# Two transformer layers with masked attention and routed expert feed-forward blocks

A Trainium2 kernel in raw Bass, and a series of changes to it. Each change is traced through the code, then its result is given.

The kernel runs eight batches through a first layer of attention and top-two expert routing, then through 40 expert slots of 128 rows, then through a second layer with one picked expert per batch. Each engine has its own instruction stream: sync issues most transfers, the tensor engine fills PSUM banks, the scalar and vector engines evacuate them, and GPSIMD does masks, sums and indirect transfers. Semaphores carry every order between streams, with most counts computed from the batch `b`, the unit number `i` or the slot `s`. The `Work` class pairs two banks with one `filled` and one `copied` semaphore each. In the slot phase the buffers `xg`, `xgT`, `gate`, `hid`, `hidT` and `yo` are used in two halves, each reused every second slot.

## The inputs

The reference program's inputs, by name, type and shape:

~~~text
x: float32 [8, 256, 256]
ctx_1024: float32 [8, 256, 256]
_lenS2: int32 [8]
mask_Bx1x1xS2_if1: int32 [8, 1, 1, 256]
L0_attn_proj_q: float32 [8, 256, 128]
L0_attn_proj_k: float32 [256, 128]
L0_attn_proj_v: float32 [256, 128]
L0_attn_proj_o: float32 [8, 256, 128]
L0_xattn_W: float32 [256, 256]
L0_xattn_b: float32 [256]
L0_ffn_ln1_w: float32 [256]
L0_ffn_ln2_w: float32 [256]
L0_ffn_wq: float32 [256, 256]
L0_ffn_wk: float32 [256, 256]
L0_ffn_wv: float32 [256, 256]
L0_ffn_wo: float32 [256, 256]
L0_ffn_gate_w: float32 [8, 256]
L0_ffn_w1: float32 [8, 512, 256]
L0_ffn_w2: float32 [8, 256, 512]
L0_ffn_w3: float32 [8, 512, 256]
L1_attn_a: float32 [256]
L1_attn_b: float32 [256]
L1_attn_w_out: float32 [256, 256]
L1_attn_b_out: float32 [256]
L1_xattn_Wv: float32 [256, 256]
L1_xattn_bv: float32 [256]
L1_xattn_Wk: float32 [256, 256]
L1_xattn_bk: float32 [256]
L1_xattn_Wq: float32 [256, 256]
L1_xattn_bq: float32 [256]
L1_xattn_Wo: float32 [256, 256]
L1_xattn_bo: float32 [256]
L1_ffn_Wr: float32 [256, 8]
L1_ffn_br: float32 [8]
L1_ffn_W1: float32 [8, 256, 1024]
L1_ffn_b1: float32 [8, 1024]
L1_ffn_W2: float32 [8, 1024, 256]
L1_ffn_b2: float32 [8, 256]
~~~

## The kernel

This version passes the check below. Parts that the changes do not touch are left out, as marked.

~~~python
from contextlib import ExitStack
import concourse.bass as bass
from concourse import mybir
F32 = mybir.dt.float32
I32 = mybir.dt.int32
U32 = mybir.dt.uint32
ALU = mybir.AluOpType
ACT = mybir.ActivationFunctionType
AX = mybir.AxisListType
P = 128
B = 8
S = 256
D = 256
T2 = S // P
D2 = D // P
H0 = 8
HM = 16
HD = D // HM
E = 8
F0 = 512
FT0 = F0 // P
F1 = 1024
FT1 = F1 // P
TOK = B * S
REG = TOK + P
SLOTS = 2 * TOK // P + E
EPS = 1e-5
NEG0 = -1e13
NEG1 = -1e20
U_A = H0 + 1 + HM
U_C = HM
SQ0 = float(D) ** 0.5
SQM = float(HD) ** 0.5
BIG = 3e38
def build(nc, A, out):
    with ExitStack() as ctx:
        def sb(name, shape, dt=F32):
            return ctx.enter_context(nc.sbuf_tensor("s_" + name, shape, dt))
        def sem(name):
            return ctx.enter_context(nc.semaphore(name))
        rows_d = nc.dram_tensor("rows_by_expert", [E * REG, D], F32, kind="Internal").ap()
        y_d = nc.dram_tensor("expert_out", [SLOTS * P, D], F32, kind="Internal").ap()
        hx_d = nc.dram_tensor("residual", [B, P, T2 * D], F32, kind="Internal").ap()
        bank = [ctx.enter_context(nc.psum_tensor(f"bank{i}", [P, 2, 256], F32)) for i in range(8)]
        sc_ps = bank[0:2]
        pt_ps = bank[2:4]
        W_BANK = (bank[4], bank[7])
        F_BANK = (bank[5], bank[6])
# ... lines 49 to 91 left out
        def act_tile(name):
            return sb(name, [P, 2, 256])
# ... lines 94 to 96 left out
        QT = sb("QT", [P, H0, S])
        OT = sb("OT", [P, H0, S])
        KT = sb("KT", [P, S])
        V = sb("V", [P, T2, P])
# ... lines 101 to 130 left out
            def __init__(self, name):
                self.st = sb(name + "_st", [P, T2, 6])
                self.mv = sb(name + "_mv", [P, T2, 2])
                self.ve = sb(name + "_ve", [P, T2])
                self.rstd = sb(name + "_rstd", [P, T2])
                self.stats, self.mean, self.var, self.root = (
                    sem(name + s) for s in ("_stats", "_mean", "_var", "_root"))
# ... lines 138 to 176 left out
        ymul = sb("ymul", [P, B * T2, 2, E])
        xg = [x[:, 0, :], x[:, 1, :]]
        xgT = [tT[:, 0, :].rearrange("p (t n) -> p t n", t=2), tT[:, 1, :].rearrange("p (t n) -> p t n", t=2)]
        gate = [QTm[:].rearrange("p a b -> p (a b)"), KTe[:].rearrange("p a b -> p (a b)")]
        hid = [KTo[:].rearrange("p a b -> p (a b)"), Vm[:].rearrange("p a b -> p (a b)")]
        hidT = [On[:].rearrange("p a b -> p (a b)").rearrange("p (f n) -> p f n", n=P),
                h[:].rearrange("p a b -> p (a b)").rearrange("p (f n) -> p f n", n=P)]
        yo = [nT[:, 0, :], nT[:, 1, :]]
        msum = sb("msum", [P, D2])
        lr = sb("lr", [1, E])
        lmx = sb("lmx", [1, 8])
        lmi = sb("lmi", [1, 8], U32)
        x3, x3T, yT, x4, x4T, x5, x5T = x1, tT, nT, x2, xT, h, n2
        qF, kFe, kFo, vF = QTm, KTe, KTo, Vm
        rF, xF = wqm, wkm
        const_in = sem("const_in")
        w0_in = sem("w0_in")
        wA_in = sem("wA_in")
        wM_in = sem("wM_in")
        wC_in = sem("wC_in")
        consts = sem("consts")
        cv = sem("cv")
        xT_in = sem("xT_in")
        x_in = sem("x_in")
        cT_in = sem("cT_in")
        w_filled = [sem("w_filled0"), sem("w_filled1")]
# ... lines 203 to 214 left out
        x2_ok = sem("x2_ok")
        route_pos = sem("route_pos")
        n1_ok = sem("n1_ok")
        xb_ok = sem("xb_ok")
# ... lines 219 to 224 left out
        rt = sem("rt")
        cnt_ok = sem("cnt_ok")
        dl_ok = sem("dl_ok")
        el_ok = sem("el_ok")
        pos_ok = sem("pos_ok")
        scattered = sem("scattered")
        plan = sem("plan")
        padded = sem("padded")
        zeroed = sem("zeroed")
        xg_in = [sem("xg_in0"), sem("xg_in1")]
        b_x = sem("b_x")
        b_xs = sem("b_xs")
        b_h = sem("b_h")
        b_gate = sem("b_gate")
        b_hid = sem("b_hid")
        b_t = sem("b_t")
        b_ts = sem("b_ts")
        b_y = sem("b_y")
        b_ys = sem("b_ys")
        y_out = [sem("y_out0"), sem("y_out1")]
        gi = sem("gi")
        yk_in = sem("yk_in")
        hx_in = sem("hx_in")
        comb1 = sem("comb1")
        comb = sem("comb")
        c_r = sem("c_r")
        x3_ok = sem("x3_ok")
        scan_ok = sem("scan_ok")
        x4_ok = sem("x4_ok")
# ... lines 254 to 262 left out
        out_done = sem("out_done")
        def need(eng, s, n):
            if isinstance(n, int) and n <= 0:
                return
            eng.wait_ge(s, n)
        def apart(eng):
            eng.nop(nofuse=True)
        class Work:
            def __init__(self, banks, filled, copied, per, base):
                self.banks, self.filled, self.copied, self.per, self.base = banks, filled, copied, per, base
            def ps(self, i):
                return self.banks[i % 2]
            def n(self, b, i):
                return b * self.per[i % 2] + (self.base[i % 2] + i // 2)
            def free(self, eng, b, i):
                need(eng, self.copied[i % 2], self.n(b, i))
            def full(self, eng, b, i):
                need(eng, self.filled[i % 2], self.n(b, i) + 1)
            def out(self, eng, b, i):
                need(eng, self.copied[i % 2], self.n(b, i) + 1)
            def fill(self, ins, i):
                ins.then_inc(self.filled[i % 2], 1)
            def copy(self, ins, i):
                ins.then_inc(self.copied[i % 2], 1)
        (CTXW, ATTN0, X1T, XATT, N1T, QM, KM, VM, OM, OMT, PROJ, N2T, LOGIT, RANK) = range(8, 22)
        WA = Work(W_BANK, w_filled, w_copied, (11, 11), (0, 0))
        FA = Work(F_BANK, f_filled, f_copied, (3, 2), (0, 0))
        (K1, V1, X3T, SSM, X4T, Q1, O1, O1T, PROJ1, X5T, ROUTE) = range(11)
        WC = Work(W_BANK, w_filled, w_copied, (6, 5), (11 * B, 11 * B))
        FC = Work(F_BANK, f_filled, f_copied, (3, 2), (3 * B, 2 * B))
        U0 = U_A * B
        block = ctx.enter_context(nc.Block())
        @block.sync
        def _(sp):
            for t, name in ((wq0, "wq0"), (wk0, "wk0"), (wv0, "wv0")):
                sp.dma_start(t[:], A[name]).then_inc(w0_in, 16)
            sp.dma_start(xT[:], A["xT"][0]).then_inc(xT_in, 16)
            sp.dma_start(cT[:], A["cT"][0]).then_inc(cT_in, 16)
            sp.dma_start(x[:], A["x"][0]).then_inc(x_in, 16)
            sp.dma_start(lens_i[:], A["lens"].partition_broadcast(P)).then_inc(const_in, 16)
            sp.dma_start(bx[:], A["bx"].partition_broadcast(P)).then_inc(const_in, 16)
            sp.dma_start(ln2w[:], A["ln2w"].partition_broadcast(P)).then_inc(const_in, 16)
            sp.dma_start(bv1[:], A["bv1"].partition_broadcast(P)).then_inc(const_in, 16)
            for t, name in ((ln1w, "ln1w"), (av, "a"), (bvec, "b"), (bq1, "bq1"), (bk1, "bk1"), (br1, "br1"),
                            (wr, "wr")):
                sp.dma_start(t[:], A[name]).then_inc(const_in, 16)
            for t, name in ((wo0, "wo0"), (wx, "wx"), (wqm, "wqm"), (wkm, "wkm"), (wvm, "wvm"), (wom, "wom"),
                            (wg, "wg")):
                sp.dma_start(t[:], A[name]).then_inc(wA_in, 16)
            def loads(b, last):
                for t, name in ((w1, "w1"), (w3, "w3"), (w2, "w2")):
                    sp.dma_start(t[:, bass.ds(b, 1)].rearrange("p e a n -> p (e a n)"),
                                 A[name][bass.ds(b, 1)].rearrange("e p a n -> p (e a n)")).then_inc(wM_in, 16)
                if not last:
                    FA.full(sp, b, 4)
                    sp.dma_start(xT[:], A["xT"][bass.ds(b + 1, 1)].rearrange("e p a n -> p (e a) n")).then_inc(xT_in, 16)
                    WA.out(sp, b, ATTN0)
                    sp.dma_start(x[:], A["x"][bass.ds(b + 1, 1)].rearrange("e p a n -> p (e a) n")).then_inc(x_in, 16)
                    sp.wait_ge(scores, U_A * b + H0 + 1)
                    sp.dma_start(cT[:], A["cT"][bass.ds(b + 1, 1)].rearrange("e p a n -> p (e a) n")).then_inc(cT_in, 16)
                sp.wait_ge(hx_ok, b + 1)
                sp.dma_start(hx_d[bass.ds(b, 1)].rearrange("e p n -> p (e n)"),
                             xb[:].rearrange("p a b -> p (a b)")).then_inc(hx_out, 16)
            loads(0, False)
            with sp.Fori(1, B - 1) as b:
                loads(b, False)
            loads(B - 1, True)
            WA.full(sp, B - 1, RANK)
            for t, name in ((wq1, "wq1"), (wk1, "wk1"), (wv1, "wv1"), (wo1, "wo1")):
                sp.dma_start(t, A[name]).then_inc(wC_in, 16)
            sp.dma_start(wout[:], A["wout"]).then_inc(wC_in, 16)
            sp.wait_ge(n2_ok, B)
            sp.dma_start(bout[:], A["bout"].partition_broadcast(P)).then_inc(wC_in, 16)
            sp.dma_start(bo1[:], A["bo1"].partition_broadcast(P)).then_inc(wC_in, 16)
            sp.wait_ge(plan, 14)
            sp.wait_ge(padded, 16 * E)
            sp.wait_ge(scattered, 64 * B)
            def slot_load(t, p, first):
                s = 2 * t + p
                if not first:
                    sp.wait_ge(b_x, s - 1)
                apart(sp)
                row = sp.value_load(slot_r[0:1, bass.ds(s, 1)], min_val=0, max_val=E * REG - P)
                sp.dma_start(xg[p], rows_d[bass.ds(row, P)]).then_inc(xg_in[p], 16)
            def slot_store(t, p):
                s = 2 * t + p
                sp.wait_ge(b_ys, s + 1)
                sp.dma_start(y_d[bass.ds(s * P, P)], yo[p]).then_inc(y_out[p], 16)
            for p in range(2):
                slot_load(0, p, True)
            with sp.Fori(0, SLOTS // 2 - 1) as t:
                for p in range(2):
                    slot_load(t + 1, p, False)
                    slot_store(t, p)
            for p in range(2):
                slot_store(SLOTS // 2 - 1, p)
            for p in range(2):
                sp.wait_ge(y_out[p], 16 * (SLOTS // 2))
            sp.wait_ge(hx_out, 16 * B)
            def loads_c(b, first):
                if not first:
                    sp.wait_ge(comb, b)
                    WC.full(sp, b - 1, V1)
                sp.dma_start(x[:], hx_d[bass.ds(b, 1)].rearrange("e p n -> p (e n)")).then_inc(hx_in, 16)
                sp.dma_start(cT[:], A["cT"][bass.ds(b, 1)].rearrange("e p a n -> p (e a) n")).then_inc(cT_in, 16)
                if not first:
                    sp.wait_ge(mask1_ok, b)
                sp.dma_start(mask_i[:], A["mask"][bass.ds(b, 1)].rearrange("b n -> (b n)").partition_broadcast(P)).then_inc(mi_in, 16)
            def expert_load(b):
                sp.wait_ge(pick_ok, b + 1)
                if not isinstance(b, int) or b > 0:
                    FC.full(sp, b - 1, 4)
                    FC.out(sp, b - 1, 3)
                    sp.wait_ge(f_r, b)
                apart(sp)
                e = sp.value_load(lmi[0:1, 0:1], min_val=0, max_val=E - 1)
                sp.dma_start(W1s, A["W1"][bass.ds(e, 1)].rearrange("e p a n -> p (e a) n")).then_inc(ex_in, 16)
                sp.dma_start(W2s, A["W2"][bass.ds(e, 1)].rearrange("e p a n -> p (e a) n")).then_inc(ex_in, 16)
                sp.dma_start(b1s[:], A["b1"][bass.ds(e, 1)].rearrange("e p n -> p (e n)")).then_inc(ex_in, 16)
                sp.dma_start(b2s[:], A["b2"][bass.ds(e, 1)].rearrange("b n -> (b n)").partition_broadcast(P)).then_inc(ex_in, 16)
            def store_c(b):
                sp.wait_ge(f_out, b + 1)
                sp.dma_start(out[bass.ds(b, 1)].rearrange("e (a p) n -> p (e a) n", p=P), xF[:]).then_inc(out_done, 16)
            loads_c(0, True)
            loads_c(1, False)
# ... lines 388 to 397 left out
        def _(g):
# ... lines 399 to 401 left out
            g.memset(half[:], -0.5).then_inc(consts, 1)
            g.memset(run[:], 0.0).then_inc(consts, 1)
            g.wait_ge(cv, 2)
            g.affine_select(out=ident[:], in_=ident[:], compare_op=ALU.not_equal, fill=1.0, base=0,
# ... lines 406 to 413 left out
            g.iota(thr[:], [[P, TOK // P]], base=0, channel_multiplier=0, **big).then_inc(consts, 1)
            g.iota(si[:], [[1, SLOTS]], base=0, channel_multiplier=0, **big).then_inc(consts, 1)
            g.iota(pidx[:], [[1, 1]], base=0, channel_multiplier=1, **big).then_inc(consts, 1)
            g.wait_ge(const_in, 16 * 11)
            g.tensor_copy(lens[:], lens_i[:]).then_inc(len_ok, 1)
            g.wait_ge(len_ok, 1)
            def root(n, k):
                g.wait_ge(n.var, k)
                g.tensor_tensor(n.rstd[:], n.ve[:], half[:], ALU.pow).then_inc(n.root, 1)
            pc = sb("pc", [P, 1])
            qn = sb("qn", [P, T2])
            def layer0(b):
                g.tensor_copy(pc[:], lens[:, bass.ds(b, 1)]).then_inc(len_ok, 1)
                g.wait_ge(len_ok, 2 * b + 2)
                apart(g)
                g.tensor_scalar(qn[:], qi[:], pc[:, 0:1], NEG0 * SQ0, ALU.is_ge, ALU.mult).then_inc(len_ok, 1)
                g.wait_ge(len_ok, 2 * b + 3)
                apart(g)
                for t in range(T2):
                    ins = g.tensor_scalar(mask0[:, t, :], ki[:], pc[:, 0:1], qn[:, t:t + 1], ALU.is_ge, ALU.mult)
                ins.then_inc(mask_ok, 1)
                root(nA, 4 * b + 1)
                g.wait_ge(x1_ok, b + 1)
                need(g, hx_out, 16 * b)
                for t in range(T2):
                    ins = g.tensor_tensor(xb[:, t, :], x1[:, t, :], bx[:], ALU.add)
                ins.then_inc(xb_ok, 1)
                root(nA, 4 * b + 2)
                root(nA, 4 * b + 3)
                WA.out(g, b, PROJ)
                g.wait_ge(x2_ok, b + 1)
                g.tensor_tensor(xb[:], h[:], x2[:], ALU.add).then_inc(hx_ok, 1)
                root(nA, 4 * b + 4)
                g.wait_ge(pos_ok, b + 1)
                apart(g)
                for t in range(T2):
                    for k in range(2):
                        j = 2 * t + k
                        g.indirect_dma_start(rows_d, bass.IndirectOffsetOnAxis(ap=posu[:, j:j + 1], axis=0),
                                             n2[:, t, :], None).then_inc(scattered, 16)
            layer0(0)
            with g.Fori(1, B) as b:
                layer0(b)
            g.wait_ge(scattered, 64 * B)
            g.memset(zero, 0.0).then_inc(zeroed, 1)
            g.wait_ge(zeroed, 1)
            g.wait_ge(plan, 14)
            for e in range(E):
                g.indirect_dma_start(rows_d, bass.IndirectOffsetOnAxis(ap=padu[:, e:e + 1], axis=0),
                                     zero, None).then_inc(padded, 16)
            def gather(b):
                need(g, comb, b)
                need(g, yk_in, 64 * b)
                g.tensor_copy(gidx[:], yu_all[:, bass.ds(b, 1), :].rearrange("p b n -> p (b n)")).then_inc(gi, 1)
                g.wait_ge(gi, b + 1)
                apart(g)
                for t in range(T2):
                    for k in range(2):
                        j = 2 * t + k
                        g.indirect_dma_start(yk[k][:, t, :], None, y_d,
                                             bass.IndirectOffsetOnAxis(ap=gidx[:, j:j + 1], axis=0)).then_inc(yk_in, 16)
            def layer1(b, first, last):
                root(nC, 3 * b + 1)
                if not last:
# ... lines 478 to 486 left out
                ins.then_inc(cb, 1)
                if not first:
                    ffn_part(b - 1)
                root(nC, 3 * b + 3)
            def ffn_part(b):
                g.wait_ge(ex_in, 64 * (b + 1))
                g.wait_ge(x5_ok, b + 1)
                need(g, f_out, b)
                for t in range(T2):
                    ins = g.tensor_tensor(rF[:, t, :], x5[:, t, :], b2s[:], ALU.add)
                ins.then_inc(f_r, 1)
                root(nF, b + 1)
            for p in range(2):
                g.wait_ge(y_out[p], 16 * (SLOTS // 2))
            g.wait_ge(plan, 17)
            g.wait_ge(wC_in, 16 * 7)
            gather(0)
            layer1(0, True, False)
            with g.Fori(1, B - 1) as b:
                layer1(b, False, False)
            layer1(B - 1, False, True)
            ffn_part(B - 1)
        @block.scalar
        def _(a):
            def exps(src, dst, bias, scale, acc, nm):
                a.wait_ge(smax, nm)
                for t in range(T2):
                    ins = a.activation(dst[:, t, :], src[:, t, :], ACT.Exp, bias=bias[:, t:t + 1], scale=scale,
                                       accum_out=acc(t))
                ins.then_inc(expd, 1)
            def copy_f(b, i):
                FA.full(a, b, i)
                ps = FA.ps(i)
                if i > 0:
                    ins = a.activation(QT[:, 2 * i - 2:2 * i, :], ps[:], ACT.Copy)
                else:
                    a.activation(KT[:], ps[:, 0, :], ACT.Copy)
                    ins = a.activation(V[:], ps[:, 1, :].rearrange("p (t n) -> p t n", t=2), ACT.Copy)
                FA.copy(ins, i)
            def copy_w(W, b, i, dst):
                W.full(a, b, i)
                W.copy(a.activation(dst, W.ps(i)[:], ACT.Copy), i)
            for i in range(5):
                copy_f(0, i)
            def layer0(b, last):
                for i in range(H0 + 3):
                    if i < H0:
                        u = U_A * b + i
                        if i >= 3:
                            a.wait_ge(turned, u - 2)
                        exps(sc_ps[i % 2], probs[i % 3], nmax[:, i % 4], 1.0,
                             lambda t: rs0[:, i % 3, t:t + 1], u + 1)
                    if i >= 3:
                        j = i - 3
                        WA.full(a, b, j)
                        WA.copy(a.activation(OT[:, j, :], WA.ps(j)[:, 0, :], ACT.Copy), j)
                copy_w(WA, b, CTXW, cW[:])
                if not last:
                    copy_f(b + 1, 0)
                    copy_f(b + 1, 1)
                copy_w(WA, b, X1T, tT[:])
                exps(probs[2], probs[2], nmax[:, 0], -1.0, lambda t: rs0[:, 0, t:t + 1], U_A * b + H0 + 1)
                if not last:
                    copy_f(b + 1, 2)
                    copy_f(b + 1, 3)
                if not last:
                    copy_f(b + 1, 4)
                WA.full(a, b, N1T)
                for t in range(D2):
                    ins = a.activation(nT[:, t, :], WA.ps(N1T)[:, t, :], ACT.Copy, scale=ln1w[:, t:t + 1])
                WA.copy(ins, N1T)
                WA.full(a, b, QM)
                WA.copy(a.activation(QTm[:], WA.ps(QM)[:], ACT.Copy, scale=1.0 / SQM), QM)
                WA.full(a, b, KM)
                a.activation(KTe[:], WA.ps(KM)[:], ACT.Copy, scale=even[:, 0:1])
                WA.copy(a.activation(KTo[:], WA.ps(KM)[:], ACT.Copy, scale=odd[:, 0:1]), KM)
                for k in range(HM):
                    u = U_A * b + H0 + 1 + k
                    if k >= 3:
                        a.wait_ge(turned, u - 2)
                    exps(sc_ps[k % 2], probs[k % 3], nmax[:, k % 4], 1.0,
                         lambda t: rsm[:, t, k:k + 1], u + 1)
                copy_w(WA, b, OMT, tT[:])
                copy_w(WA, b, N2T, nT[:])
                a.wait_ge(dl_ok, b + 1)
                a.activation(el[:], dl[:], ACT.Exp).then_inc(el_ok, 1)
            a.wait_ge(consts, 14)
            layer0(0, False)
            with a.Fori(1, B - 1) as b:
                layer0(b, False)
            layer0(B - 1, True)
            a.activation(ah[:], av[:], ACT.Tanh).then_inc(consts, 1)
            def slot(s, p, first):
                a.wait_ge(b_x, s + 1)
                if not first:
                    a.wait_ge(b_h, s - 1)
                a.activation(xgT[p], bank[p][:, 0, :].rearrange("p (t n) -> p t n", t=2), ACT.Copy).then_inc(b_xs, 1)
                a.wait_ge(b_h, s + 1)
                if not first:
                    a.wait_ge(b_hid, s - 1)
                a.activation(gate[p], bank[2 + 2 * p][:].rearrange("p a b -> p (a b)"), ACT.Silu).then_inc(b_gate, 1)
            def slot_out(s, p, first):
                a.wait_ge(b_t, s + 1)
                if not first:
                    need(a, b_y, s - 1)
                a.activation(hidT[p], bank[6][:].rearrange("p a (c n) -> p (a c) n", n=P), ACT.Copy).then_inc(b_ts, 1)
            slot(0, 0, True)
            slot_out(0, 0, True)
            slot(1, 1, True)
            def slots(t):
                slot_out(2 * t - 1, 1, False)
                slot(2 * t, 0, False)
                slot_out(2 * t, 0, False)
                slot(2 * t + 1, 1, False)
            slots(1)
            with a.Fori(2, SLOTS // 2) as t:
                slots(t)
            slot_out(SLOTS - 1, 1, False)
            def ffn_up(b, i):
                FC.full(a, b, i)
                if i == 0:
                    a.wait_ge(ex_in, 64 * (b + 1))
                for j in range(2):
                    f = 2 * i + j
                    ins = a.activation(hF[:, f, :], FC.ps(i)[:, j, :], ACT.Relu, bias=b1s[:, f:f + 1])
                FC.copy(ins, i)
            def layer1(b, first):
                WC.full(a, b, K1)
                for t in range(D2):
# ... lines 616 to 646 left out
        def _(pe):
            def mm(o, l, rh, k, n):
                return pe.matmul(o, l, rh, start=(k == 0), stop=(k == n - 1))
            def proj(b, i):
                FA.free(pe, b, i)
                ps = FA.ps(i)
                if i > 0:
                    for j in range(2):
                        hh = 2 * i - 2 + j
                        for t in range(D2):
                            ins = mm(ps[:, j, :], wq0[:, t, hh * P:(hh + 1) * P], xT[:, t, :], t, D2)
                else:
                    for t in range(D2):
                        mm(ps[:, 0, :], wk0[:, t, :], xT[:, t, :], t, D2)
                    for m in range(T2):
                        for t in range(D2):
                            ins = mm(ps[:, 1, m * P:(m + 1) * P], xT[:, t, m * P:(m + 1) * P], wv0[:, t, :], t, D2)
                FA.fill(ins, i)
            def turn(W, b, i, src):
                W.free(pe, b, i)
                for t in range(T2):
                    for d in range(D2):
                        ins = pe.transpose(W.ps(i)[:, d, t * P:(t + 1) * P], src[:, t, d * P:(d + 1) * P], ident[:])
                W.fill(ins, i)
            def lin(W, b, i, lT, rh, n=D):
                W.free(pe, b, i)
                for t in range(T2):
                    for d in range(D2):
                        ins = mm(W.ps(i)[:, t, 0:n], lT[:, d, t * P:(t + 1) * P], rh[:, d, :], d, D2)
                W.fill(ins, i)
            def linT(W, b, i, w, xt):
                W.free(pe, b, i)
                for o in range(D2):
                    for d in range(D2):
                        ins = mm(W.ps(i)[:, o, :], w[:, d, o * P:(o + 1) * P], xt[:, d, :], d, D2)
                W.fill(ins, i)
            def turn_probs(src, k, u, ringed):
                if ringed:
                    pe.wait_ge(turned_sb, u - 1)
                for t in range(T2):
                    for m in range(T2):
                        ins = pe.transpose(pt_ps[k % 2][:, m, t * P:(t + 1) * P], src[:, t, m * P:(m + 1) * P], ident[:])
                ins.then_inc(turned, 1)
# ... lines 690 to 709 left out
                            for m in range(T2):
                                ins = mm(W.ps(oi)[:, t, k * HD:(k + 1) * HD], probsT[k % 2][:, m, t * P:(t + 1) * P],
                                         v[:, m, k * HD:(k + 1) * HD], m, T2)
                        if k < HM - 1:
                            ins.then_inc(pv, 1)
                        else:
                            W.fill(ins, oi)
                    between(i)
            pe.wait_ge(consts, 12)
            pe.wait_ge(w0_in, 16 * 3)
            pe.wait_ge(xT_in, 16)
            for i in range(5):
                proj(0, i)
            pe.wait_ge(wA_in, 16 * 7)
            def layer0(b, last):
                def u(k):
                    return U_A * b + k
                FA.out(pe, b, 0)
                for i in range(H0 + 3):
                    if i < H0:
                        if i % 2 == 0:
                            FA.out(pe, b, 1 + i // 2)
                        if i >= 2:
# ... lines 733 to 792 left out
                lin(WA, b, LOGIT, nT, wg, E)
                pe.wait_ge(cnt_ok, b + 1)
                WA.free(pe, b, RANK)
                rk = WA.ps(RANK)[:, 0, :]
                mm(rk[:, 0:E], upper[:], cnt[:, 0, :], 0, 1)
                mm(rk[:, E:2 * E], upper[:], cnt[:, 1, :], 0, 2)
                mm(rk[:, E:2 * E], ones[:], cnt[:, 0, :], 1, 2)
                mm(rk[:, 2 * E:3 * E], ones[:], cnt[:, 0, :], 0, 2)
                WA.fill(mm(rk[:, 2 * E:3 * E], ones[:], cnt[:, 1, :], 1, 2), RANK)
            layer0(0, False)
            with pe.Fori(1, B - 1) as b:
                layer0(b, False)
            layer0(B - 1, True)
            def slot_x(t, p):
                pe.wait_ge(xg_in[p], 16 * (t + 1))
                for d in range(D2):
                    ins = pe.transpose(bank[p][:, 0, d * P:(d + 1) * P], xg[p][:, d * P:(d + 1) * P], ident[:])
                ins.then_inc(b_x, 1)
            def slot_up(s, p, first):
                e = pe.value_load(slot_e[0:1, bass.ds(s, 1)], min_val=0, max_val=E - 1)
                pe.wait_ge(b_xs, s + 1)
                if not first:
                    pe.wait_ge(b_hid, s - 1)
                for w, o in ((w1, 2), (w3, 3)):
                    for d in range(D2):
                        ins = mm(bank[o + 2 * p][:].rearrange("p a b -> p (a b)"), xgT[p][:, d, :],
                                 w[:, bass.ds(e, 1), d, :].rearrange("p e n -> p (e n)"), d, D2)
                ins.then_inc(b_h, 1)
                return e
            def slot_t(s, p, first):
                pe.wait_ge(b_hid, s + 1)
                if not first:
                    pe.wait_ge(b_ts, s)
                for f in range(FT0):
                    ins = pe.transpose(bank[6][:].rearrange("p a b -> p (a b)")[:, f * P:(f + 1) * P],
                                       hid[p][:, f * P:(f + 1) * P], ident[:])
                ins.then_inc(b_t, 1)
            def slot_down(s, p, first):
                e = pe.value_load(slot_e[0:1, bass.ds(s, 1)], min_val=0, max_val=E - 1)
                pe.wait_ge(b_ts, s + 1)
                if not first:
                    pe.wait_ge(b_ys, s)
                for f in range(FT0):
                    ins = mm(bank[7][:, 0, :], hidT[p][:, f, :], w2[:, bass.ds(e, 1), f, :].rearrange("p e n -> p (e n)"),
                             f, FT0)
                ins.then_inc(b_y, 1)
            pe.wait_ge(plan, 14)
            pe.wait_ge(wM_in, 48 * B)
            slot_x(0, 0)
            slot_up(0, 0, True)
            slot_x(0, 1)
            slot_t(0, 0, True)
            slot_up(1, 1, True)
            slot_down(0, 0, True)
            with pe.Fori(1, SLOTS // 2) as t:
                slot_x(t, 0)
                slot_t(2 * t - 1, 1, False)
                slot_up(2 * t, 0, False)
                slot_down(2 * t - 1, 1, False)
                slot_x(t, 1)
                slot_t(2 * t, 0, False)
                slot_up(2 * t + 1, 1, False)
                slot_down(2 * t, 0, False)
            slot_t(SLOTS - 1, 1, False)
            slot_down(SLOTS - 1, 1, False)
            def ffn_up(b, i):
                FC.free(pe, b, i)
                for j in range(2):
                    f = 2 * i + j
                    for d in range(D2):
                        ins = mm(FC.ps(i)[:, j, :], W1s[:, d, f * P:(f + 1) * P], x5T[:, d, :], d, D2)
                FC.fill(ins, i)
            def ffn_down(b):
                FC.out(pe, b, 2)
                FC.out(pe, b, 3)
                for t in range(T2):
                    for f in range(FT1):
                        ins = mm(FC.ps(4)[:, t, :], hF[:, f, t * P:(t + 1) * P], W2s[:, f, :], f, FT1)
                FC.fill(ins, 4)
            def layer1(b, first):
                pe.wait_ge(cT_in, 16 * B + 16 * (b + 1))
                linT(WC, b, K1, wk1, cT)
# ... lines 875 to 886 left out
                def between(i):
                    if first:
                        return
                    if i in (3, 5, 7, 9):
                        if i == 3:
                            pe.wait_ge(ex_in, 64 * b)
                        ffn_up(b - 1, (i - 3) // 2)
                    if i == 12:
                        ffn_down(b - 1)
# ... lines 896 to 916 left out
        def _(v):
# ... lines 918 to 924 left out
            v.tensor_scalar(bko[:], bk1[:], odd[:, 0:1], None, ALU.mult).then_inc(consts, 1)
            def finish_norm(n, k, src, dst, done, mean=True):
                v.wait_ge(n.root, k + 1)
                for t in range(T2):
# ... lines 929 to 945 left out
            def squares(n, k, src, junk):
                for t in range(T2):
                    ins = v.tensor_tensor_reduce(junk[:, t, :], src[:, t, :], src[:, t, :], 1.0, 0.0, ALU.mult, ALU.add,
                                                 n.st[:, t, 0:1])
                ins.then_inc(n.stats, 1)
                v.wait_ge(n.stats, k + 1)
                v.tensor_scalar(n.ve[:], n.st[:, :, 0], 1.0 / D, EPS, ALU.mult, ALU.add).then_inc(n.var, 1)
            def max_of(u, k):
                v.wait_ge(scores, u + 1)
                v.tensor_reduce(nmax[:, k % 4, :], sc_ps[k % 2][:], AX.X, ALU.max, negate=True).then_inc(smax, 1)
            def masked_max(u, k, mask, scale, src, dst):
                v.wait_ge(scores, u + 1)
                apart(v)
                for t in range(T2):
                    ins = v.tensor_tensor_reduce(dst[:, t, :], src[:, t, :], mask(t), -scale, BIG, ALU.add, ALU.min,
                                                 nmax[:, k % 4, t:t + 1])
                ins.then_inc(smax, 1)
            def copy_turned(u, k, used=None):
                v.wait_ge(turned, u + 1)
                if used:
                    used()
                v.tensor_copy(probsT[k % 2][:], pt_ps[k % 2][:]).then_inc(turned_sb, 1)
# ... lines 968 to 976 left out
            RT = 8
            def layer0(b):
                def u(k):
                    return U_A * b + k
# ... lines 981 to 1061 left out
                v.tensor_tensor(cnt[:], sel[:, :, 0, :], sel[:, :, 1, :], ALU.add).then_inc(cnt_ok, 1)
                v.tensor_copy(sel_all[:, bass.ds(b, 1), :].rearrange("p b n -> p (b n)"),
                              sel[:].rearrange("p t k e -> p (t k e)"))
                v.wait_ge(el_ok, b + 1)
                v.tensor_scalar(e1[:], el[:], 1.0, None, ALU.add).then_inc(rt, 1)
                v.wait_ge(rt, RT * b + 5)
                v.reciprocal(pk[:, :, 0], e1[:]).then_inc(rt, 1)
                v.wait_ge(rt, RT * b + 6)
                v.tensor_tensor(pk[:, :, 1], pk[:, :, 0], el[:], ALU.mult).then_inc(rt, 1)
                WA.full(v, b, RANK)
                v.tensor_tensor(rank[:], WA.ps(RANK)[:, 0, 0:2 * E].rearrange("p (t e) -> p t e", t=2),
                                run[:].unsqueeze(1).broadcast_to([P, T2, E]), ALU.add).then_inc(route_pos, 1)
                v.wait_ge(route_pos, 3 * b + 1)
                WA.copy(v.tensor_tensor(run[:], WA.ps(RANK)[:, 0, 2 * E:3 * E], run[:], ALU.add), RANK)
                WA.out(v, b, RANK)
                v.wait_ge(rt, RT * b + 7)
                v.tensor_copy(pk_all[:, bass.ds(b, 1), :].rearrange("p b n -> p (b n)"), pk[:].rearrange("p t k -> p (t k)"))
                v.tensor_copy(rank_all[:, bass.ds(b, 1), :].rearrange("p b n -> p (b n)"), rank[:].rearrange("p t e -> p (t e)"))
                v.tensor_tensor(rowat[:], rank[:], ebase[:].unsqueeze(1).broadcast_to([P, T2, E]), ALU.add).then_inc(rt, 1)
                v.wait_ge(rt, RT * b + 8)
                for k in range(2):
                    ins = v.tensor_tensor(rowsel[:, :, k, :], sel[:, :, k, :], rowat[:], ALU.mult)
                ins.then_inc(route_pos, 1)
                v.wait_ge(route_pos, 3 * b + 2)
                v.tensor_reduce(posf[:], rowsel[:].rearrange("p t k e -> p (t k) e"), AX.X, ALU.add).then_inc(route_pos, 1)
                v.wait_ge(route_pos, 3 * b + 3)
                v.tensor_copy(posu[:], posf[:]).then_inc(pos_ok, 1)
            layer0(0)
            with v.Fori(1, B) as b:
                layer0(b)
            step = [0]
            def link(ins):
                step[0] += 1
                ins.then_inc(plan, 1)
                v.wait_ge(plan, step[0])
            link(v.tensor_tensor(tcmp[:], run[:].unsqueeze(2).broadcast_to([P, E, TOK // P]),
                                 thr[:].unsqueeze(1).broadcast_to([P, E, TOK // P]), ALU.is_gt))
            link(v.tensor_reduce(tiles[:], tcmp[:], AX.X, ALU.add))
            link(v.tensor_tensor_scan(tend[:], ones[:, 0:E], tiles[:], 0.0, ALU.mult, ALU.add))
            link(v.tensor_tensor(tbeg[:], tend[:], tiles[:], ALU.subtract))
            link(v.tensor_tensor(padf[:], run[:], ebase[:], ALU.add))
            link(v.tensor_scalar(padf[:], padf[:], pidx[:, 0:1], None, ALU.add))
            link(v.tensor_copy(padu[:], padf[:]))
            sl = si[:].unsqueeze(2).broadcast_to([P, SLOTS, E])
            v.tensor_tensor(inA[:], tbeg[:].unsqueeze(1).broadcast_to([P, SLOTS, E]), sl, ALU.is_le)
            link(v.tensor_tensor(inB[:], tend[:].unsqueeze(1).broadcast_to([P, SLOTS, E]), sl, ALU.is_gt))
            link(v.tensor_tensor(inA[:], inA[:], inB[:], ALU.mult))
            v.scalar_tensor_tensor(rbase[:], tbeg[:], -float(P), ebase[:], ALU.mult, ALU.add)
# ... lines 1110 to 1113 left out
            v.tensor_copy(slot_e[:], slf[:, 0, :])
            v.tensor_reduce(slf[:, 1, :], inB[:], AX.X, ALU.add).then_inc(route_pos, 1)
            v.wait_ge(route_pos, 3 * B + 1)
            link(v.tensor_copy(slot_r[:], slf[:, 1, :]))
            assert step[0] == 14
            v.tensor_scalar(ybase[:], tbeg[:], float(P), None, ALU.mult).then_inc(route_pos, 1)
            v.wait_ge(route_pos, 3 * B + 2)
            ra = rank_all[:].rearrange("p b (t e) -> p (b t) e", e=E)
            link(v.tensor_tensor(ra, ra, ybase[:].unsqueeze(1).broadcast_to([P, B * T2, E]), ALU.add))
            sa = sel_all[:].rearrange("p b (t k e) -> p (b t) k e", k=2, e=E)
            for k in range(2):
                ins = v.tensor_tensor(ymul[:, :, k, :], sa[:, :, k, :], ra, ALU.mult)
            link(ins)
            v.tensor_reduce(yf[:], ymul[:].rearrange("p t k e -> p (t k) e"), AX.X, ALU.add).then_inc(route_pos, 1)
            v.wait_ge(route_pos, 3 * B + 3)
            link(v.tensor_copy(yu_all[:].rearrange("p b n -> p (b n)"), yf[:]))
            def slot(s, p, first):
                v.wait_ge(b_gate, s + 1)
                if not first:
                    v.wait_ge(b_t, s - 1)
                v.tensor_tensor(hid[p], bank[3 + 2 * p][:].rearrange("p a b -> p (a b)"), gate[p], ALU.mult).then_inc(b_hid, 1)
            def slot_y(t, p, first):
                s = 2 * t + p
                v.wait_ge(b_y, s + 1)
                if not first:
                    need(v, y_out[p], 16 * t)
                v.tensor_copy(yo[p], bank[7][:, 0, :]).then_inc(b_ys, 1)
            slot(0, 0, True)
            slot(1, 1, True)
            slot_y(0, 0, True)
            def slots(t):
                slot(2 * t, 0, False)
                slot_y(t - 1, 1, False)
                slot(2 * t + 1, 1, False)
                slot_y(t, 0, False)
            slots(1)
            with v.Fori(2, SLOTS // 2) as t:
                slots(t)
            slot_y(SLOTS // 2 - 1, 1, False)
            def ffn_end(b):
                FC.full(v, b, 4)
                v.wait_ge(f_r, b + 1)
                FC.copy(v.tensor_tensor(rF[:], FC.ps(4)[:], rF[:], ALU.add), 4)
                FC.out(v, b, 4)
                stats(nF, b, b, rF)
                need(v, out_done, 16 * b)
                finish_norm(nF, b, rF, xF, f_out)
            def layer1(b, first):
                v.wait_ge(mi_in, 16 * (b + 1))
                v.tensor_scalar(mask1[:], mask_i[:], 0.0, NEG1, ALU.is_equal, ALU.mult).then_inc(mask1_ok, 1)
                WC.full(v, b, V1)
                WC.copy(v.tensor_tensor(vF[:], WC.ps(V1)[:], bv1[:].unsqueeze(1).broadcast_to([P, 2, D]), ALU.add), V1)
                v.wait_ge(yk_in, 64 * (b + 1))
                v.wait_ge(hx_in, 16 * (b + 1))
                v.tensor_copy(pk[:].rearrange("p t k -> p (t k)"), pk_all[:, bass.ds(b, 1), :].rearrange("p b n -> p (b n)")).then_inc(comb1, 1)
                v.wait_ge(comb1, 2 * b + 1)
                for t in range(T2):
# ... lines 1171 to 1225 left out
    def tiled(w):
        return np.asarray(w).reshape(2, P, -1).transpose(1, 0, 2)
    def a(name):
        return np.asarray(inputs[name])
    def turned(x):
        return x.reshape(B, S, 2, P).transpose(0, 3, 2, 1)
# ... lines 1232 to 1274 left out
def kernel(**inputs):
# ... lines 1276 to 1279 left out
    for name, v in lay(inputs).items():
        arrays[f"in_{name}"] = v
        A[name] = nc.dram_tensor(f"in_{name}", v.shape, mybir.dt.from_np(v.dtype), kind="ExternalInput").ap()
    out = nc.dram_tensor("out_0", [B, S, D], F32, kind="ExternalOutput").ap()
# ... lines 1284 to 1287 left out
~~~

## The check

Each version is built for the chip and then run in the instruction-level simulator with its race detector on. The run must end, and the outputs must be finite and agree with the reference within bounds. A version can fail by a data race (a PSUM bank conflict among them), a semaphore race, a deadlock, NaN or inf, wrong values, a read of memory that it has not written, or a refusal by the build. The simulator fills memory that was never written with NaN and refuses most reads of bytes that still belong to an earlier tile.

## Change 1, to the kernel above

~~~diff
--- before.py
+++ after.py
@@ -323,8 +323,7 @@
                 sp.wait_ge(hx_ok, b + 1)
                 sp.dma_start(hx_d[bass.ds(b, 1)].rearrange("e p n -> p (e n)"),
                              xb[:].rearrange("p a b -> p (a b)")).then_inc(hx_out, 16)
-            loads(0, False)
-            with sp.Fori(1, B - 1) as b:
+            with sp.Fori(0, B - 1) as b:
                 loads(b, False)
             loads(B - 1, True)
             WA.full(sp, B - 1, RANK)
@@ -451,8 +450,7 @@
                         j = 2 * t + k
                         g.indirect_dma_start(rows_d, bass.IndirectOffsetOnAxis(ap=posu[:, j:j + 1], axis=0),
                                              n2[:, t, :], None).then_inc(scattered, 16)
-            layer0(0)
-            with g.Fori(1, B) as b:
+            with g.Fori(0, B) as b:
                 layer0(b)
             g.wait_ge(scattered, 64 * B)
             g.memset(zero, 0.0).then_inc(zeroed, 1)
@@ -571,8 +569,7 @@
                 a.wait_ge(dl_ok, b + 1)
                 a.activation(el[:], dl[:], ACT.Exp).then_inc(el_ok, 1)
             a.wait_ge(consts, 14)
-            layer0(0, False)
-            with a.Fori(1, B - 1) as b:
+            with a.Fori(0, B - 1) as b:
                 layer0(b, False)
             layer0(B - 1, True)
             a.activation(ah[:], av[:], ACT.Tanh).then_inc(consts, 1)
@@ -588,19 +585,16 @@
             def slot_out(s, p, first):
                 a.wait_ge(b_t, s + 1)
                 if not first:
-                    need(a, b_y, s - 1)
+                    a.wait_ge(b_y, s - 1)
                 a.activation(hidT[p], bank[6][:].rearrange("p a (c n) -> p (a c) n", n=P), ACT.Copy).then_inc(b_ts, 1)
             slot(0, 0, True)
             slot_out(0, 0, True)
             slot(1, 1, True)
-            def slots(t):
+            with a.Fori(1, SLOTS // 2) as t:
                 slot_out(2 * t - 1, 1, False)
                 slot(2 * t, 0, False)
                 slot_out(2 * t, 0, False)
                 slot(2 * t + 1, 1, False)
-            slots(1)
-            with a.Fori(2, SLOTS // 2) as t:
-                slots(t)
             slot_out(SLOTS - 1, 1, False)
             def ffn_up(b, i):
                 FC.full(a, b, i)
@@ -799,8 +793,7 @@
                 mm(rk[:, E:2 * E], ones[:], cnt[:, 0, :], 1, 2)
                 mm(rk[:, 2 * E:3 * E], ones[:], cnt[:, 0, :], 0, 2)
                 WA.fill(mm(rk[:, 2 * E:3 * E], ones[:], cnt[:, 1, :], 1, 2), RANK)
-            layer0(0, False)
-            with pe.Fori(1, B - 1) as b:
+            with pe.Fori(0, B - 1) as b:
                 layer0(b, False)
             layer0(B - 1, True)
             def slot_x(t, p):
@@ -849,7 +842,7 @@
                 slot_t(2 * t - 1, 1, False)
                 slot_up(2 * t, 0, False)
                 slot_down(2 * t - 1, 1, False)
-                slot_x(t, 1)
+                slot_x(2 * t + 1, 1)
                 slot_t(2 * t, 0, False)
                 slot_up(2 * t + 1, 1, False)
                 slot_down(2 * t, 0, False)
@@ -1070,8 +1063,7 @@
                 v.tensor_tensor(pk[:, :, 1], pk[:, :, 0], el[:], ALU.mult).then_inc(rt, 1)
                 WA.full(v, b, RANK)
                 v.tensor_tensor(rank[:], WA.ps(RANK)[:, 0, 0:2 * E].rearrange("p (t e) -> p t e", t=2),
-                                run[:].unsqueeze(1).broadcast_to([P, T2, E]), ALU.add).then_inc(route_pos, 1)
-                v.wait_ge(route_pos, 3 * b + 1)
+                                run[:].unsqueeze(1).broadcast_to([P, T2, E]), ALU.add)
                 WA.copy(v.tensor_tensor(run[:], WA.ps(RANK)[:, 0, 2 * E:3 * E], run[:], ALU.add), RANK)
                 WA.out(v, b, RANK)
                 v.wait_ge(rt, RT * b + 7)
@@ -1086,8 +1078,7 @@
                 v.tensor_reduce(posf[:], rowsel[:].rearrange("p t k e -> p (t k) e"), AX.X, ALU.add).then_inc(route_pos, 1)
                 v.wait_ge(route_pos, 3 * b + 3)
                 v.tensor_copy(posu[:], posf[:]).then_inc(pos_ok, 1)
-            layer0(0)
-            with v.Fori(1, B) as b:
+            with v.Fori(0, B) as b:
                 layer0(b)
             step = [0]
             def link(ins):
@@ -1136,19 +1127,16 @@
                 s = 2 * t + p
                 v.wait_ge(b_y, s + 1)
                 if not first:
-                    need(v, y_out[p], 16 * t)
+                    v.wait_ge(y_out[p], 16 * t)
                 v.tensor_copy(yo[p], bank[7][:, 0, :]).then_inc(b_ys, 1)
             slot(0, 0, True)
             slot(1, 1, True)
             slot_y(0, 0, True)
-            def slots(t):
+            with v.Fori(1, SLOTS // 2) as t:
                 slot(2 * t, 0, False)
                 slot_y(t - 1, 1, False)
                 slot(2 * t + 1, 1, False)
                 slot_y(t, 0, False)
-            slots(1)
-            with v.Fori(2, SLOTS // 2) as t:
-                slots(t)
             slot_y(SLOTS // 2 - 1, 1, False)
             def ffn_end(b):
                 FC.full(v, b, 4)
~~~

The change folds peeled first passes into their loops, replaces two `need` calls by plain waits, drops the `route_pos` increment and wait between writing `rank` and updating `run`, and passes `2 * t + 1` to one `slot_x` call. Two things are to be checked: whether the remaining increments of `route_pos` reach every count still waited for, and whether `xg_in[1]` reaches the count that `slot_x` waits for.

After the edit a vector pass adds 2 to `route_pos`, from the last `rowsel` product and the reduction into `posf`. The next wait is `v.wait_ge(route_pos, 3 * b + 2)`: at `b` = 0 it asks for 2 and finds 1, so it is never met. `xg_in[1]` is also short. With `slot_x(2 * t + 1, 1)`, `t` = 1 asks for 64, yet loads 1 and 3 give 32, and load 5 waits for `b_x` at 4, which this same `slot_x` must supply.

Both stops lie behind an earlier line. The sum into `rank` reads `run`; the next instruction writes `run`. The last wait on vector work before them, `v.wait_ge(rt, RT * b + 6)`, covers the reciprocal, and `WA.full(v, b, RANK)` covers matmuls that waited for `cnt_ok`, signalled earlier still. Nothing orders the write behind that read: a data race, met first in the pass. The Trainium skill (VectorE: DVE Perf Modes) measures stale data between two vector instructions for a read after a write and reports none for a write after a read, so here it is the check's rule that is broken.

Verdict: it fails with a data race.

Result: the version failed with a data race.

~~~text
RaceCondition: Single-core race (core 0)
WRITE(s_run) without proper synchronization with prior op READ(s_run) which is DVE instruction #135, but this WRITE is only synchronized with DVE instructions through #133.
Prior Instruction I-3882 : DVE TensorTensor wait:S[w_filled1]>=R[DVE_tmp_3832] out=[dt.float32@s_rank_set:[[16, 128], [1, 16]]] in=[dt.float32@bank7_set:[[512, 128], [1, 16]], dt.float32@s_run_set:[[8, 128], [0, 2], [1, 8]]] op=AluOpType.add 
Current Instruction I-3883 : DVE TensorTensor out=[dt.float32@s_run_set:[[8, 128], [1, 8]]] in=[dt.float32@bank7_set+16:[[512, 128], [1, 8]], dt.float32@s_run_set:[[8, 128], [1, 8]]] op=AluOpType.add  update:S[w_copied1]++1
~~~

## Change 2, to the kernel above

~~~diff
--- before.py
+++ after.py
@@ -323,8 +323,7 @@
                 sp.wait_ge(hx_ok, b + 1)
                 sp.dma_start(hx_d[bass.ds(b, 1)].rearrange("e p n -> p (e n)"),
                              xb[:].rearrange("p a b -> p (a b)")).then_inc(hx_out, 16)
-            loads(0, False)
-            with sp.Fori(1, B - 1) as b:
+            with sp.Fori(0, B - 1) as b:
                 loads(b, False)
             loads(B - 1, True)
             WA.full(sp, B - 1, RANK)
@@ -451,8 +450,7 @@
                         j = 2 * t + k
                         g.indirect_dma_start(rows_d, bass.IndirectOffsetOnAxis(ap=posu[:, j:j + 1], axis=0),
                                              n2[:, t, :], None).then_inc(scattered, 16)
-            layer0(0)
-            with g.Fori(1, B) as b:
+            with g.Fori(0, B) as b:
                 layer0(b)
             g.wait_ge(scattered, 64 * B)
             g.memset(zero, 0.0).then_inc(zeroed, 1)
@@ -571,8 +569,7 @@
                 a.wait_ge(dl_ok, b + 1)
                 a.activation(el[:], dl[:], ACT.Exp).then_inc(el_ok, 1)
             a.wait_ge(consts, 14)
-            layer0(0, False)
-            with a.Fori(1, B - 1) as b:
+            with a.Fori(0, B - 1) as b:
                 layer0(b, False)
             layer0(B - 1, True)
             a.activation(ah[:], av[:], ACT.Tanh).then_inc(consts, 1)
@@ -1086,8 +1083,7 @@
                 v.tensor_reduce(posf[:], rowsel[:].rearrange("p t k e -> p (t k) e"), AX.X, ALU.add).then_inc(route_pos, 1)
                 v.wait_ge(route_pos, 3 * b + 3)
                 v.tensor_copy(posu[:], posf[:]).then_inc(pos_ok, 1)
-            layer0(0)
-            with v.Fori(1, B) as b:
+            with v.Fori(0, B) as b:
                 layer0(b)
             step = [0]
             def link(ins):
@@ -1136,7 +1132,7 @@
                 s = 2 * t + p
                 v.wait_ge(b_y, s + 1)
                 if not first:
-                    need(v, y_out[p], 16 * t)
+                    v.wait_ge(y_out[p], 16 * t)
                 v.tensor_copy(yo[p], bank[7][:, 0, :]).then_inc(b_ys, 1)
             slot(0, 0, True)
             slot(1, 1, True)
~~~

The change folds the peeled first `layer0` or `loads` pass into the loop on the sync, GPSIMD, scalar and vector engines, and makes the `y_out` wait in `slot_y` unconditional. Two things are to be checked: whether every wait in the rolled bodies asks for a correct, reachable count at `b` = 0, and whether the `y_out[1]` wait for slot 1 can be met before any store from `yo[1]`.

`need` returns without a wait only for a Python integer of zero or less; for a loop variable it emits `wait_ge`. At `b` = 0 `need(g, hx_out, 16 * b)` thus waits for 0, which a fresh semaphore meets, and no store of `xb` precedes it. The other counts come from the same function bodies and equal those of the peeled pass: `FA.full(sp, b, 4)` asks `f_filled[0]` for 3, the fills of units 0, 2 and 4 by `proj`; `sp.wait_ge(hx_ok, b + 1)` asks for 1; `len_ok` stands at 1 and reaches 2 and 3 within the pass. The trips are 7 plus `layer0(B - 1, True)` or `loads(B - 1, True)` on scalar and sync, and 8 on GPSIMD and vector.

`slot_y(0, 1, False)` serves slot 1 with `t` = 0, so its line waits for `y_out[1]` at 0 and goes on at once. No store from `yo[1]` can be pending: `slot_store(0, 1)` waits for `b_ys` at 2, which this very copy supplies. Slot 3, the next user of `yo[1]`, waits for 16, one whole store on that half's own semaphore.

Verdict: it passes the check.

Result: the version passed the check.

## Change 3, on top of change 2

~~~diff
--- before.py
+++ after.py
@@ -585,19 +585,16 @@
             def slot_out(s, p, first):
                 a.wait_ge(b_t, s + 1)
                 if not first:
-                    need(a, b_y, s - 1)
+                    a.wait_ge(b_y, s - 1)
                 a.activation(hidT[p], bank[6][:].rearrange("p a (c n) -> p (a c) n", n=P), ACT.Copy).then_inc(b_ts, 1)
             slot(0, 0, True)
             slot_out(0, 0, True)
             slot(1, 1, True)
-            def slots(t):
+            with a.Fori(1, SLOTS // 2) as t:
                 slot_out(2 * t - 1, 1, False)
                 slot(2 * t, 0, False)
                 slot_out(2 * t, 0, False)
                 slot(2 * t + 1, 1, False)
-            slots(1)
-            with a.Fori(2, SLOTS // 2) as t:
-                slots(t)
             slot_out(SLOTS - 1, 1, False)
             def ffn_up(b, i):
                 FC.full(a, b, i)
@@ -796,8 +793,7 @@
                 mm(rk[:, E:2 * E], ones[:], cnt[:, 0, :], 1, 2)
                 mm(rk[:, 2 * E:3 * E], ones[:], cnt[:, 0, :], 0, 2)
                 WA.fill(mm(rk[:, 2 * E:3 * E], ones[:], cnt[:, 1, :], 1, 2), RANK)
-            layer0(0, False)
-            with pe.Fori(1, B - 1) as b:
+            with pe.Fori(0, B - 1) as b:
                 layer0(b, False)
             layer0(B - 1, True)
             def slot_x(t, p):
@@ -1137,14 +1133,11 @@
             slot(0, 0, True)
             slot(1, 1, True)
             slot_y(0, 0, True)
-            def slots(t):
+            with v.Fori(1, SLOTS // 2) as t:
                 slot(2 * t, 0, False)
                 slot_y(t - 1, 1, False)
                 slot(2 * t + 1, 1, False)
                 slot_y(t, 0, False)
-            slots(1)
-            with v.Fori(2, SLOTS // 2) as t:
-                slots(t)
             slot_y(SLOTS // 2 - 1, 1, False)
             def ffn_end(b):
                 FC.full(v, b, 4)
~~~

The change moves the tensor engine's first `layer0` pass into its loop, rolls `slots(1)` into the scalar and vector slot loops, and makes the `b_y` wait in `slot_out` unconditional. Two things are to be checked: whether the tensor engine's waits in `layer0` hold valid counts at `b` = 0, and whether the `b_y` and `y_out` waits at `t` = 1 order the first writes of `hidT[1]` and `yo[1]` correctly.

At `b` = 0 `FA.out(pe, b, 0)` asks `f_copied[0]` for 1, which the scalar engine's `copy_f(0, 0)` gives ahead of its own loop. `WA.free` goes through `need`; for units 0 and 1 the loop value is 0, the emitted wait is met, and no earlier unit has used `bank[4]` or `bank[7]`. For `RANK`, unit 21, it asks `w_copied[1]` for 10, the copies of units 1, 3 and so on to 19. `pe.wait_ge(cnt_ok, b + 1)` asks for 1. Seven trips and `layer0(B - 1, True)` make eight passes.

At `t` = 1 `slot_out(1, 1, False)` waits for `b_y` at 0. `hidT[1]` has had no `slot_down` reader yet, so nothing need be counted; slot 2 then waits for 1, the read of `hidT[0]` by slot 0. `slot_y(0, 1, False)` waits for `y_out[1]` at 0, before any store from `yo[1]`, since that store needs `b_ys` at 2 from this copy. `slot_y(1, 0, False)` waits for 16, the store of slot 0. Trips 1 to 19 make the `slot` calls for slots 2 to 39 and the `slot_out` and `slot_y` calls for slots 1 to 38; the calls after the loops serve slot 39.

Verdict: it passes the check.

Result: the version passed the check.

## Change 4, on top of change 3

~~~diff
--- before.py
+++ after.py
@@ -190,7 +190,6 @@
         qF, kFe, kFo, vF = QTm, KTe, KTo, Vm
         rF, xF = wqm, wkm
         const_in = sem("const_in")
-        w0_in = sem("w0_in")
         wA_in = sem("wA_in")
         wM_in = sem("wM_in")
         wC_in = sem("wC_in")
@@ -231,7 +230,7 @@
         plan = sem("plan")
         padded = sem("padded")
         zeroed = sem("zeroed")
-        xg_in = [sem("xg_in0"), sem("xg_in1")]
+        xg_in = sem("xg_in")
         b_x = sem("b_x")
         b_xs = sem("b_xs")
         b_h = sem("b_h")
@@ -241,7 +240,7 @@
         b_ts = sem("b_ts")
         b_y = sem("b_y")
         b_ys = sem("b_ys")
-        y_out = [sem("y_out0"), sem("y_out1")]
+        y_out = sem("y_out")
         gi = sem("gi")
         yk_in = sem("yk_in")
         hx_in = sem("hx_in")
@@ -295,7 +294,7 @@
         @block.sync
         def _(sp):
             for t, name in ((wq0, "wq0"), (wk0, "wk0"), (wv0, "wv0")):
-                sp.dma_start(t[:], A[name]).then_inc(w0_in, 16)
+                sp.dma_start(t[:], A[name]).then_inc(wA_in, 16)
             sp.dma_start(xT[:], A["xT"][0]).then_inc(xT_in, 16)
             sp.dma_start(cT[:], A["cT"][0]).then_inc(cT_in, 16)
             sp.dma_start(x[:], A["x"][0]).then_inc(x_in, 16)
@@ -336,27 +335,24 @@
             sp.wait_ge(plan, 14)
             sp.wait_ge(padded, 16 * E)
             sp.wait_ge(scattered, 64 * B)
-            def slot_load(t, p, first):
-                s = 2 * t + p
+            def slot_load(s, p, first):
                 if not first:
                     sp.wait_ge(b_x, s - 1)
                 apart(sp)
                 row = sp.value_load(slot_r[0:1, bass.ds(s, 1)], min_val=0, max_val=E * REG - P)
-                sp.dma_start(xg[p], rows_d[bass.ds(row, P)]).then_inc(xg_in[p], 16)
-            def slot_store(t, p):
-                s = 2 * t + p
+                sp.dma_start(xg[p], rows_d[bass.ds(row, P)]).then_inc(xg_in, 16)
+            def slot_store(s, p):
                 sp.wait_ge(b_ys, s + 1)
-                sp.dma_start(y_d[bass.ds(s * P, P)], yo[p]).then_inc(y_out[p], 16)
-            for p in range(2):
-                slot_load(0, p, True)
+                sp.dma_start(y_d[bass.ds(s * P, P)], yo[p]).then_inc(y_out, 16)
+            for s in range(2):
+                slot_load(s, s, True)
             with sp.Fori(0, SLOTS // 2 - 1) as t:
                 for p in range(2):
-                    slot_load(t + 1, p, False)
-                    slot_store(t, p)
+                    slot_load(2 * t + (2 + p), p, False)
+                    slot_store(2 * t + p, p)
             for p in range(2):
-                slot_store(SLOTS // 2 - 1, p)
-            for p in range(2):
-                sp.wait_ge(y_out[p], 16 * (SLOTS // 2))
+                slot_store(SLOTS - 2 + p, p)
+            sp.wait_ge(y_out, 16 * SLOTS)
             sp.wait_ge(hx_out, 16 * B)
             def loads_c(b, first):
                 if not first:
@@ -494,8 +490,7 @@
                     ins = g.tensor_tensor(rF[:, t, :], x5[:, t, :], b2s[:], ALU.add)
                 ins.then_inc(f_r, 1)
                 root(nF, b + 1)
-            for p in range(2):
-                g.wait_ge(y_out[p], 16 * (SLOTS // 2))
+            g.wait_ge(y_out, 16 * SLOTS)
             g.wait_ge(plan, 17)
             g.wait_ge(wC_in, 16 * 7)
             gather(0)
@@ -710,11 +705,11 @@
                             W.fill(ins, oi)
                     between(i)
             pe.wait_ge(consts, 12)
-            pe.wait_ge(w0_in, 16 * 3)
+            pe.wait_ge(wA_in, 16 * 3)
             pe.wait_ge(xT_in, 16)
             for i in range(5):
                 proj(0, i)
-            pe.wait_ge(wA_in, 16 * 7)
+            pe.wait_ge(wA_in, 16 * 10)
             def layer0(b, last):
                 def u(k):
                     return U_A * b + k
@@ -796,8 +791,8 @@
             with pe.Fori(0, B - 1) as b:
                 layer0(b, False)
             layer0(B - 1, True)
-            def slot_x(t, p):
-                pe.wait_ge(xg_in[p], 16 * (t + 1))
+            def slot_x(s, p):
+                pe.wait_ge(xg_in, 16 * (s + 1))
                 for d in range(D2):
                     ins = pe.transpose(bank[p][:, 0, d * P:(d + 1) * P], xg[p][:, d * P:(d + 1) * P], ident[:])
                 ins.then_inc(b_x, 1)
@@ -833,16 +828,16 @@
             pe.wait_ge(wM_in, 48 * B)
             slot_x(0, 0)
             slot_up(0, 0, True)
-            slot_x(0, 1)
+            slot_x(1, 1)
             slot_t(0, 0, True)
             slot_up(1, 1, True)
             slot_down(0, 0, True)
             with pe.Fori(1, SLOTS // 2) as t:
-                slot_x(t, 0)
+                slot_x(2 * t, 0)
                 slot_t(2 * t - 1, 1, False)
                 slot_up(2 * t, 0, False)
                 slot_down(2 * t - 1, 1, False)
-                slot_x(t, 1)
+                slot_x(2 * t + 1, 1)
                 slot_t(2 * t, 0, False)
                 slot_up(2 * t + 1, 1, False)
                 slot_down(2 * t, 0, False)
@@ -1124,21 +1119,20 @@
                 if not first:
                     v.wait_ge(b_t, s - 1)
                 v.tensor_tensor(hid[p], bank[3 + 2 * p][:].rearrange("p a b -> p (a b)"), gate[p], ALU.mult).then_inc(b_hid, 1)
-            def slot_y(t, p, first):
-                s = 2 * t + p
+            def slot_y(s, p, first):
                 v.wait_ge(b_y, s + 1)
                 if not first:
-                    v.wait_ge(y_out[p], 16 * t)
+                    v.wait_ge(y_out, 16 * (s - 1))
                 v.tensor_copy(yo[p], bank[7][:, 0, :]).then_inc(b_ys, 1)
             slot(0, 0, True)
             slot(1, 1, True)
             slot_y(0, 0, True)
             with v.Fori(1, SLOTS // 2) as t:
                 slot(2 * t, 0, False)
-                slot_y(t - 1, 1, False)
+                slot_y(2 * t - 1, 1, False)
                 slot(2 * t + 1, 1, False)
-                slot_y(t, 0, False)
-            slot_y(SLOTS // 2 - 1, 1, False)
+                slot_y(2 * t, 0, False)
+            slot_y(SLOTS - 1, 1, False)
             def ffn_end(b):
                 FC.full(v, b, 4)
                 v.wait_ge(f_r, b + 1)
~~~

The change counts the first weight loads on `wA_in` instead of `w0_in`, and merges each pair of semaphores `xg_in` and `y_out` into one counted by slot. Two things are to be checked: whether `wA_in` at 48 means that `wq0`, `wk0` and `wv0` have all landed, and whether the `xg_in` and `y_out` counts waited for prove that the particular slot's transfer has completed.

Sync now issues ten transfers that each add 16 to `wA_in`: `wq0`, `wk0`, `wv0`, and further down the seven from `wo0` to `wg`. No wait stands between the third and the fourth, so they can be in flight together. `pe.wait_ge(wA_in, 16 * 3)` is the line that should hold `proj` until `wq0`, `wk0` and `wv0` are in. The Trainium skill (DMA: Bandwidth & Descriptors) says that a transfer's increments come from engines finishing independently, and that transfers sharing a semaphore fill each other's count. So 48 can be 40 from the first three and 8 from `wo0`: a semaphore race.

The merged counts have the same fault. `slot_load(s, s, True)` issues slots 0 and 1 back to back, so `xg_in` at 16 does not single out slot 0. Slot 2 waits for `y_out` at 16 while stores 0 and 1 can both be in flight. Those waits come after all of layer 0, so the one on `wA_in` is met first.

Verdict: it fails with a semaphore race.

Result: the version failed with a semaphore race.

~~~text
SemaphoreRace: SP (I-69) increments semaphore 113:wA_in from 48 to 64 and is not ordered after PE (I-1319)'s wait for it >= 48, which can be met by SP (I-52) (incremented it to 16), SP (I-53) (incremented it to 32), SP (I-54) (incremented it to 48) and also by SP (I-53) (incremented it to 32), SP (I-54) (incremented it to 48) and this update: on hardware the wait may pass after either.
~~~
